# A change to a kernel

A Trainium2 kernel in Tile. Each change is traced through the code before it is run; then its result is given, and at the end why.

## The inputs

From the reference program:

~~~python
kernel_name = 'mk_adj_resnorm_d4_adj_256_1f9602'
~~~

The reference program's inputs, by name, type and shape:

~~~text
x: float32 [4096, 256]
adj: float32 [4096, 4096]
L0_gnn_W: float32 [512, 256]
L0_gnn_b: float32 [256]
L1_gnn_W1: float32 [64, 256]
L1_gnn_W2: float32 [64, 64]
L1_gnn_W3: float32 [64, 256]
L1_gnn_U1: float32 [2, 256, 256]
L1_gnn_U2: float32 [2, 256, 256]
L1_gnn_ln_g: float32 [256]
L1_gnn_ln_b: float32 [256]
L2_gnn_weight: float32 [513, 256]
L2_gnn_bias: float32 [256]
L3_gnn_W: float32 [256, 256]
L3_gnn_b: float32 [256]
~~~

## The kernel

This version passes the check below. Parts that the changes do not touch are left out, as marked.

~~~python
import math
from contextlib import ExitStack
import numpy as np
import concourse.bass as bass
import concourse.tile as tile
from concourse import mybir
from concourse.masks import make_identity
from concourse._compat import with_exitstack
F32 = mybir.dt.float32
I32 = mybir.dt.int32
U8 = mybir.dt.uint8
F8 = mybir.dt.float8e4
U16 = mybir.dt.uint16
BF16 = mybir.dt.bfloat16
F32R = mybir.dt.float32r
AF = mybir.ActivationFunctionType
ALU = mybir.AluOpType
AX = mybir.AxisListType
PSUM = bass.MemoryType.PSUM
DRAM = bass.MemoryType.DRAM
P = 128
D = 256
DA = 64
STEPS = 2
TOP_P = 0.9
LN_EPS = 1e-5
UPPER = -4096
BITS_HI = 0x3F800001
ALL_BITS = 30
NG = 16
PROBES = 5
LATER = (1, 4)
KEPT = 16
MATCHES_LATER = 3
MATCHES = 1
PAD = 8 * MATCHES_LATER
AIM = 0.65
TINY = 1e-18
PER_ONE = 7.0
SLOTS_IN = 9
@with_exitstack
def gnn_stack(ctx, tc, x, adjt, adjn, w0, b0, w1, w2t, w3t, u1t, u2t, ln_g, ln_b, w2, b2, w3, b3, out):
    nc = tc.nc
    N = x.shape[0]
    NT = N // P
    LC = min(512, N)
    NLC = N // LC
    JP = min(8, NT)
    NJP = NT // JP
    J0 = min(4, NT)
    BITS_LO = int(np.array(0.09 / N, np.float32).view(np.int32))
    const = ctx.enter_context(tc.tile_pool(name="const", bufs=1))
    xpool = ctx.enter_context(tc.tile_pool(name="xpool", bufs=1))
    hpool = ctx.enter_context(tc.tile_pool(name="hpool", bufs=1))
    work = ctx.enter_context(tc.tile_pool(name="work", bufs=2))
    dram = ctx.enter_context(tc.tile_pool(name="dram", bufs=1, space=DRAM))
    ps_two = ctx.enter_context(tc.tile_pool(name="ps_two", bufs=1, space=PSUM))
    ps_acc = ctx.enter_context(tc.tile_pool(name="ps_acc", bufs=1, space=PSUM))
    ps_tr = ctx.enter_context(tc.tile_pool(name="ps_tr", bufs=2, space=PSUM))
    ps_lg = ctx.enter_context(tc.tile_pool(name="ps_lg", bufs=2, space=PSUM))
    mm_bank = ps_two.tile([P, 2, D], F32, name="mm_bank")
    acc_bank = ps_two.tile([P, 2, D], F32, name="acc_bank")
    turns = {"mm": 0, "acc": 0}
    def half(bank):
        turns[bank] ^= 1
        return (mm_bank if bank == "mm" else acc_bank)[:, turns[bank], :]
    def load_bcast(pool, src, name):
        t = pool.tile([P, src.shape[0]], F32, name=name)
        nc.scalar.dma_start(t, src[None, :].to_broadcast([P, src.shape[0]]))
        return t
    keys = ExitStack()
    kS = keys.enter_context(tc.tile_pool(name="keys", bufs=1)).tile([P, N], F32R, name="kS")
    ident = const.tile([P, P], F32, name="ident")
    make_identity(nc, ident)
    ones_col = const.tile([P, 1], F32, name="ones_col")
    nc.vector.memset(ones_col, 1.0)
    mhalf = const.tile([P, 1], F32, name="mhalf")
    nc.vector.memset(mhalf, -0.5)
    rs = const.tile([P, NT], F32, name="rs")
    dinv = const.tile([P, NT], F32, name="dinv")
    nef = const.tile([P, NT], F32, name="nef")
    wq_sb = const.tile([P, 2, 2 * DA], F32, name="wq_sb")
    w3t_sb = const.tile([P, 2, 2 * DA], F32, name="w3t_sb")
    x1_d = dram.tile([N, D], F32, name="x1_d")
    x1b_d = dram.tile([N, D], F32, name="x1b_d")
    x2_d = dram.tile([N + P, D], F32, name="x2_d")
    x3_d = dram.tile([N, D], F32, name="x3_d")
    zu_d = dram.tile([N + P, 2 * D], F32, name="zu_d")
    xa_d = dram.tile([N + P, D], F32, name="xa_d")
    xf_d = dram.tile([N, D], F32, name="xf_d")
    list_d = [dram.tile([N + P, 1], I32, name=f"list{n}_d") for n in range(STEPS)]
    adj8_d = [dram.tile([P, NT, P], F8, name=f"adj8_{it}_d") for it in range(NT)]
    h_d = dram.tile([N + P, D], F32, name="h_d")
    k_d = dram.tile([N + P, P], F32, name="k_d")
    blank = const.tile([P, NT], I32, name="blank")
    nc.gpsimd.iota(blank, pattern=[[1, NT]], base=0, channel_multiplier=NT)
    nc.vector.tensor_scalar(blank, blank, P - 1, None, op0=ALU.bitwise_and)
    nc.vector.tensor_scalar(blank, blank, float(N), None, op0=ALU.add)
    def rows(t, it):
        return t[it * P : (it + 1) * P, :]
    def all_rows(t):
        return t.rearrange("(t p) d -> p t d", p=P)
    def load_w(pool, src, name):
        t = pool.tile([P, src.shape[0] // P, src.shape[1]], F32, name=name)
        nc.scalar.dma_start(t, src.rearrange("(c p) o -> p c o", p=P))
        return t
    def adj_piece(pool, src, it, c, tag, jp=JP, bufs=4):
        t = pool.tile([P, jp, P], F32R, tag=tag, name=f"{tag}_{it}_{c}", bufs=bufs)
        nc.gpsimd.dma_start(t, src[it, :, c * jp : (c + 1) * jp, :])
        return t
    def split(up, dst, src, copy=nc.scalar.copy):
        nc.vector.tensor_scalar(up, src.bitcast(I32), UPPER, None, op0=ALU.bitwise_and)
        copy(dst[:, :, :D], up.bitcast(F32))
        nc.vector.tensor_sub(dst[:, :, D:], src, up.bitcast(F32))
    def load_halves(scratch, src, queue, cols=slice(None), ahead=2, copy=nc.scalar.copy):
        xh = hpool.tile([P, NT, 2 * D], F32R, tag="H", name="xh")
        W = J0 * D
        for c in range(NT // J0):
            s = slice(c * J0, (c + 1) * J0)
            t, up = (scratch[:, k * W : (k + 1) * W].rearrange("p (j d) -> p j d", d=D) for k in (c % ahead, ahead + c % 2))
            if queue is None:
                t = src[:, s, :]
            else:
                queue.dma_start(t, all_rows(src)[:, s, cols])
            split(up.bitcast(I32), xh[:, s, :], t, copy)
        return xh
    def adj_matmul(pool, acc, it, halves, piece, each=None):
        for c in range(NJP):
            a = piece(it, c)
            for j in range(JP):
                jt = c * JP + j
                nc.tensor.matmul(acc, a[:, j, :], halves(jt), start=(jt == 0), stop=(jt == NT - 1))
            if each is not None:
                each(c, a)
    def transposed(*srcs):
        n = 2 * len(srcs)
        ps = ps_tr.tile([P, 4, P], F32, tag="tr", name="tr")
        for s, src in enumerate(srcs):
            for c in range(2):
                nc.tensor.transpose(ps[:, 2 * s + c, :], src[:, c * P : (c + 1) * P], ident)
        t = work.tile([P, 4, P], F32, tag="xt", name="xt")
        nc.scalar.copy(t[:, :n, :], ps[:, :n, :])
        return t
    def ln_stats(t):
        st = work.tile([P, 6], F32, tag="bn6", name="bn6")
        nc.vector.bn_stats(st, t)
        mv = work.tile([P, 2], F32, tag="bn2", name="bn2")
        nc.vector.bn_aggr(mv, st)
        ve = work.tile([P, 1], F32, tag="ve", name="ve")
        nc.vector.tensor_scalar(ve, mv[:, 1:2], LN_EPS, None, op0=ALU.add)
        r = work.tile([P, 1], F32, tag="rstd", name="rstd")
        nc.gpsimd.tensor_tensor(r, ve, mhalf, op=ALU.pow)
        return mv, r
    def ln_apply(dst, t, stats):
        mv, r = stats
        nc.vector.tensor_scalar(dst, t, mv[:, 0:1], r, op0=ALU.subtract, op1=ALU.mult)
    def upper(ps):
        up = work.tile([P, P], I32, tag="upk", name="upk", bufs=1)
        nc.vector.tensor_scalar(up, ps.bitcast(I32), UPPER, None, op0=ALU.bitwise_and)
        return up.bitcast(F32)
    def make_keys(xt, dst):
        ps = ps_lg.tile([P, 512], F32, tag="lg", name="k_ps")
        for c in range(2):
            nc.tensor.matmul(ps[:, :P], w3t_sb[:, c, :], xt[:, c, :], start=(c == 0), stop=(c == 1))
        up = upper(ps[:, :P])
        nc.scalar.copy(dst[:DA, :], up[:DA, :])
        nc.vector.tensor_sub(dst[DA:, :], ps[DA:, :P], up[DA:, :])
    with tc.tile_pool(name="l0", bufs=1) as l0, tc.tile_pool(name="l0w", bufs=2) as l0w:
        w1_sb = l0.tile([DA, D], F32, name="w1_sb")
        nc.scalar.dma_start(w1_sb, w1)
        w2t_sb = l0.tile([DA, DA], F32, name="w2t_sb")
        nc.scalar.dma_start(w2t_sb, w2t)
        w0_sb = l0.tile([P, 2, 2 * D], F32, name="w0_sb")
# ... lines 174 to 177 left out
        for c in range(NT // J0):
            t = l0.tile([P, J0, D], F32, tag="in", name="x_in", bufs=SLOTS_IN)
            nc.sync.dma_start(t, all_rows(x)[:, c * J0 : (c + 1) * J0, :])
            x_in.append(t)
        lb_sb = load_bcast(l0, ln_b, "lb_sb")
        b0_sb = load_bcast(l0, b0, "b0_sb")
        for c in range(2):
            ps = half("mm")
            nc.tensor.matmul(ps[:, :DA], w1_sb[:, c * P : (c + 1) * P], w2t_sb, start=True, stop=True)
            for h in range(2):
                nc.scalar.copy(wq_sb[:, c, h * DA : (h + 1) * DA], ps[:, :DA])
        for h in range(2):
            nc.scalar.dma_start(w3t_sb[:, :, h * DA : (h + 1) * DA], w3t.rearrange("(c p) o -> p c o", p=P))
        for t in list_d:
            nc.sync.dma_start(t[:N, :].rearrange("(p k) o -> p (k o)", k=NT), blank)
        x1 = xpool.tile([P, NT, D], F32, tag="X", name="x1")
        y0h = hpool.tile([P, NT, 2 * D], F32R, tag="H", name="y0h")
        deg1 = l0.tile([P, NT], F32, name="deg1")
        ones_bf = l0.tile([P, 1], BF16, name="ones_bf")
        nc.vector.memset(ones_bf, 1.0)
        def l0_weights(it, xt):
            ps = ps_acc.tile([P, 512], F32, tag=("acc", "nef")[it % 2], name="xw_ps")
            for c in range(2):
                nc.tensor.matmul(ps, xt[:, c, :], w0_sb[:, c, :], start=(c == 0), stop=(c == 1))
            up = l0w.tile([P, D], I32, tag="up", name="up")
            nc.vector.tensor_scalar(up, ps[:, :D].bitcast(I32), UPPER, None, op0=ALU.bitwise_and)
            nc.scalar.copy(y0h[:, it, :D], up.bitcast(F32))
            nc.vector.tensor_sub(y0h[:, it, D:], ps[:, :D], up.bitcast(F32))
            nc.vector.tensor_add(x1[:, it, :], ps[:, D:], b0_sb)
        turned = None
        for it in range(NT):
            xt = transposed(x_in[it // J0][:, it % J0, :])
            if turned is not None:
                l0_weights(it - 1, turned)
            turned = xt
        l0_weights(NT - 1, turned)
        def l0_main(it):
            acc = ps_acc.tile([P, 512], F32, tag=("acc", "nef")[it % 2], name="acc")
            a8 = l0.tile([P, NT, P], F8, tag="in", name="a8", bufs=SLOTS_IN)
            for s in (slice(0, NT // 2), slice(NT // 2, NT)):
                nc.gpsimd.dma_start(a8[:, s, :], adjt[it, :, s, :])
                nc.sync.dma_start(adj8_d[it][:, s, :], a8[:, s, :])
            def piece(it, c):
                a = l0w.tile([P, JP, P], F32R, tag="adjt", name="a", bufs=4)
                nc.scalar.copy(a, a8[:, c * JP : (c + 1) * JP, :])
                return a
            adj_matmul(l0w, acc, it, lambda jt: y0h[:, jt, :], piece)
            return acc, column_counts(a8)
        def column_counts(a8):
            pairs = a8.bitcast(U16).rearrange("p j i -> p (j i)")
            W = NT * P // 4
            s = l0w.tile([P, W], U16, tag="sums", name="sums", bufs=1)
            nc.vector.tensor_add(s, pairs[:, :W], pairs[:, W:])
            W //= 2
            nc.vector.tensor_add(s[:, :W], s[:, :W], s[:, W : 2 * W])
            words = s[:, :W].bitcast(I32)
            nc.vector.tensor_scalar(words, words, 3, None, op0=ALU.logical_shift_right)
            while W > P // 2:
                W //= 2
                nc.vector.tensor_add(s[:, :W], s[:, :W], s[:, W : 2 * W])
            counts = l0w.tile([P, P], BF16, tag="counts", name="counts")
            nc.vector.tensor_copy(counts, s[:, :W].bitcast(U8))
            return counts
        def l0_degrees(it, counts):
            pd = half("acc")
            nc.tensor.matmul(pd[:, 0:1], counts, ones_bf, start=True, stop=True)
            deg = l0w.tile([P, 1], I32, tag="deg", name="deg")
            nc.vector.tensor_scalar(deg, pd[:, 0:1], 1.0 / PER_ONE, None, op0=ALU.mult)
            rd = work.tile([P, 1], F32, tag="rdeg", name="rdeg")
            nc.vector.tensor_scalar(rd, deg, 1.0, None, op0=ALU.max)
            nc.vector.reciprocal(rd, rd)
            d1 = deg1[:, it : it + 1]
            nc.vector.tensor_scalar(d1, deg, 1.0, None, op0=ALU.add)
            nc.vector.reciprocal(rs[:, it : it + 1], d1)
            return rd
        def l0_agg(it, acc, rd):
            t = l0w.tile([P, D], F32, tag="agg", name="agg")
            nc.vector.scalar_tensor_tensor(t, acc[:, :D], rd, x1[:, it, :], op0=ALU.mult, op1=ALU.add)
            nc.vector.scalar_tensor_tensor(t, acc[:, D:], rd, t, op0=ALU.mult, op1=ALU.add)
            return t
        def l0_end(it, t):
            xi = l0w.tile([P, D], F32, tag="x0i", name="x0i")
            nc.scalar.dma_start(xi, rows(x, it))
            nc.vector.scalar_tensor_tensor(t, t, 0.0, xi, op0=ALU.max, op1=ALU.add)
            ln_apply(x1[:, it, :], t, ln_stats(t))
            x1b = l0w.tile([P, D], F32, tag="x1b", name="x1b")
            nc.vector.tensor_add(x1b, x1[:, it, :], lb_sb)
            nc.sync.dma_start(rows(x1_d, it), x1[:, it, :])
            nc.sync.dma_start(rows(x1b_d, it), x1b)
        def l0_keys(it):
            make_keys(transposed(x1[:, it, :]), kS[:, it * P : (it + 1) * P])
        acc = None
        for it in range(NT + 1):
            if it >= 1:
                agg = l0_agg(it - 1, acc, l0_degrees(it - 1, counts))
            if it < NT:
                acc, counts = l0_main(it)
            if it >= 3:
                l0_keys(it - 3)
            if it >= 1:
                l0_end(it - 1, agg)
        nc.gpsimd.tensor_tensor(dinv, deg1, mhalf.to_broadcast([P, NT]), op=ALU.pow)
        l0_keys(NT - 2)
        l0_keys(NT - 1)
    with tc.tile_pool(name="l1", bufs=1, reuse_waits="tile") as l1:
        cur = {"late": False, "n": 0, "nef_done": False}
        FIRST = [[range(k * NT // 16, (k + 1) * NT // 16) for k in range(2)]]
        FIRST.append([range(5 * NT // 32, 8 * NT // 32), range(8 * NT // 32, 11 * NT // 32)])
        ones_sq = l1.tile([P, P], F32, name="ones_sq")
        nc.vector.memset(ones_sq, 1.0)
        before = l1.tile([P, P], F32, name="before")
        nc.gpsimd.affine_select(before, ones_sq, pattern=[[1, P]], compare_op=ALU.is_gt, fill=0.0, base=0,
                                channel_multiplier=-1)
        ident_r = l1.tile([P, P], F32R, name="ident_r")
        nc.vector.tensor_copy(ident_r, ident)
        upto = l1.tile([P, PAD], F32, name="upto")
        nc.gpsimd.iota(upto, pattern=[[1, PAD]], base=0, channel_multiplier=0, allow_small_or_imprecise_dtypes=True)
        spare = l1.tile([P, 1], F32, name="spare")
        nc.gpsimd.iota(spare, pattern=[[0, 1]], base=N, channel_multiplier=1, allow_small_or_imprecise_dtypes=True)
        spare0 = l1.tile([P, 1], F32, name="spare0")
        nc.vector.memset(spare0, 0.0)
        ids = l1.tile([P, NT], I32, name="ids")
        nc.gpsimd.iota(ids, pattern=[[P, NT]], base=0, channel_multiplier=1)
        slots_of = [l1.tile([P, NT], I32, name=f"slots{n}") for n in range(STEPS)]
        def load_u(n):
            for name, src in (("u1", u1t), ("u2", u2t)):
                t = l1.tile([P, 2, D], F32, tag=name, name=name)
                nc.scalar.dma_start(t, src[n].rearrange("(c p) o -> p c o", p=P))
                cur[name] = t
        def query(xi, xt=None):
            if xt is None:
                xt = transposed(xi)
            ps = half("mm")
            for c in range(2):
                nc.tensor.matmul(ps[:, :P], wq_sb[:, c, :], xt[:, c, :], start=(c == 0), stop=(c == 1))
            up = upper(ps[:, :P])
            q = [work.tile([P, P], F32R, tag=f"q{k}", name=f"q{k}", bufs=3) for k in range(2)]
            nc.scalar.copy(q[0], up)
            nc.vector.tensor_sub(q[1], ps[:, :P], up)
            return q
        def first_queries(src):
            qs = []
            for i in range(2):
                t = work.tile([P, D], F32, tag="h", name="xq")
                nc.sync.dma_start(t, rows(src, i))
                qs.append(query(t))
            return qs
        def logits_chunk(l, q, c):
            s = slice(c * LC, (c + 1) * LC)
            pl = ps_lg.tile([P, 512], F32, tag="lg", name="lg")
            for k in range(2):
                nc.tensor.matmul(pl[:, :LC], q[k], kS[:, s], start=(k == 0), stop=(k == 1))
            nc.scalar.copy(l[:, s], pl[:, :LC])
        def logits_in(l):
            nc.vector.memset(l[:, N:], -1.0)
            return l
        def small(tag, w=1, dt=F32, bufs=2):
            if cur["late"]:
                return cur["lw"].tile([P, w], dt, tag=tag, name=f"{tag}_l", bufs=2 if w == 1 else 1)
            return work.tile([P, w], dt, tag=tag, name=tag, bufs=bufs)
        GW = max(N // NG, 8)
        ngr = N // GW
        def groups(src, dst, ngr=ngr):
            for g in range(ngr):
                nc.vector.max(dst[:, 8 * g : 8 * g + 8], src[:, g * GW : (g + 1) * GW])
        NQ = 4
        QW = N // NQ
        spare_row = l1.tile([P, 4 * QW], U8, name="spare_row")
        no_e = spare_row[:, 4 * P : 4 * P + QW]
        def sparse(st):
            return cur["n"] == 0 and st["tile"] is not None
# ... lines 349 to 361 left out
        def peak_groups(st):
            st["cand"] = cand = small("cand", 8 * ngr, bufs=1)
            groups(st["e"], cand)
            st["m"] = m = small("m")
            nc.vector.tensor_reduce(m, cand, axis=AX.X, op=ALU.max)
            nc.vector.tensor_scalar(m, m, -1.0, None, op0=ALU.mult)
            st["base"] = None
        def peak(st):
            st["m"] = m = small("m")
            nc.vector.tensor_reduce(m, st["e"][:, :N], axis=AX.X, op=ALU.max)
            nc.vector.tensor_scalar(m, m, -1.0, None, op0=ALU.mult)
# ... lines 373 to 412 left out
        def tops(st, rounds):
            cand = st["cand"]
            W = 8 * rounds
# ... lines 416 to 426 left out
        def pick(st, rounds):
            top, thr, base = st["top"], st["thr"], st["base"]
            W = 8 * rounds
# ... lines 430 to 462 left out
        def whole(st, kept):
            nc.vector.tensor_scalar(kept, kept, 1e-12, None, op0=ALU.max)
            st["sc"] = sc = small("sc")
            nc.vector.reciprocal(sc, kept)
        def flag(st):
            pb = half("mm")
            later = st.get("later")
            if later is None:
                nc.tensor.matmul(pb[:1, 0:1], st["bad"], ones_col, start=True, stop=True)
                st["nb"] = small("nbad", 1, I32)[:1, :]
                nc.scalar.copy(st["nb"], pb[:1, :1])
                return
            nc.tensor.matmul(pb[:, 0:1], ones_sq, st["bad"], start=True, stop=True)
            nc.tensor.matmul(pb[:, 1:2], before, st["bad"], start=True, stop=True)
            sofar, slot = small("sofar"), small("slot")
            nc.vector.tensor_add(sofar, later["base"], pb[:, 0:1])
            i = st["tile"]
            at, rows_i = slots_of[cur["n"]][:, i : i + 1], ids[:, i : i + 1]
            nc.vector.scalar_tensor_tensor(slot, pb[:, 1:2], later["base"], spare, op0=ALU.add, op1=ALU.subtract)
            nc.vector.scalar_tensor_tensor(at, slot, st["bad"], spare, op0=ALU.mult, op1=ALU.add)
            later["base"] = sofar
            if i == NT - 1 and cur["n"] == 0:
                st["to"] = to = small("to_last", 1, I32, 1)
                nc.vector.scalar_tensor_tensor(to, st["bad"], float(P), rows_i, op0=ALU.mult, op1=ALU.add)
            nc.gpsimd.indirect_dma_start(
                out=list_d[cur["n"]], out_offset=bass.IndirectOffsetOnAxis(ap=at, axis=0), in_=rows_i, in_offset=None)
        def bit_by_bit(st):
# ... lines 490 to 515 left out
        def settle(st, loop=False):
# ... lines 517 to 523 left out
            M = 8 * (MATCHES if st["base"] is None else MATCHES_LATER)
# ... lines 525 to 533 left out
            for c in range(NQ):
                q = slice(c * QW, (c + 1) * QW)
                nc.vector.scalar_tensor_tensor(e[:, q], e[:, q], t, e[:, q], op0=ALU.is_ge, op1=ALU.mult,
                                               accum_out=kq[:, c : c + 1])
            kept = small("kept")
            nc.vector.tensor_reduce(kept, kq, axis=AX.X, op=ALU.add)
            whole(st, kept)
        def gather(st, k):
            st["G"][k] = g = cur["w"].tile([P, D], F32, tag="G", name="G", bufs=8)
            nc.gpsimd.indirect_dma_start(
                out=g, out_offset=None, in_=x1_d, in_offset=bass.IndirectOffsetOnAxis(ap=st["at"][:, k : k + 1], axis=0))
        GP = LC // P
        def neighbours(n, i, g, acc_r, pn, xf):
            if g % 2 == 0:
                cur["a8"] = cur["w"].tile([P, 2 * GP, P], F8, tag="adj8", name="adj8", bufs=3)
                nc.sync.dma_start(cur["a8"], adj8_d[i][:, g * GP : (g + 2) * GP, :])
            a = cur["w"].tile([P, GP, P], F32R, tag="adjq", name="adjq", bufs=2)
            nc.scalar.copy(a, cur["a8"][:, g % 2 * GP : (g % 2 + 1) * GP, :])
            for j in range(GP):
                jt = g * GP + j
                nc.tensor.matmul(acc_r, a[:, j, :], xf[:, jt, :], start=(jt == 0), stop=False)
            if g + 1 == NLC:
                nc.tensor.matmul(acc_r, ident_r, xf[:, i, :], start=False, stop=True)
            if pn is not None:
                if g % (NLC // 2) == 0:
                    cur["b8"] = cur["w"].tile([P, NT // 2, P], F8, tag="adjn8", name="adjn8", bufs=2)
                    nc.gpsimd.dma_start(cur["b8"], adjn[i, :, g * GP : g * GP + NT // 2, :])
                k = g % (NLC // 2) * GP
                for j in range(GP):
                    jt = g * GP + j
                    nc.tensor.matmul(pn[:, :P], cur["a8"][:, g % 2 * GP + j, :], cur["b8"][:, k + j, :], start=(jt == 0),
                                     stop=(jt == NT - 1))
        def r_acc(i):
            return ps_acc.tile([P, 512], F32, tag=("acc", "nef")[i % 2 if cur["nef_done"] else 0], name="acc_r", bufs=1)
        def r_end(i, acc_r, pn):
            xf_new = work.tile([P, D], F32, tag="xf_new", name="xf_new", bufs=1)
            nc.scalar.activation(xf_new, acc_r[:, :D], AF.Copy, scale=rs[:, i : i + 1])
            nc.vector.scalar_tensor_tensor(xf_new, acc_r[:, D:], rs[:, i : i + 1], xf_new, op0=ALU.mult, op1=ALU.add)
            if pn is not None:
                junk = spare_row.bitcast(F32)[:, :P]
                nc.vector.scalar_tensor_tensor(junk, pn[:, :P], 1.0, ident, op0=ALU.mult, op1=ALU.mult,
                                               accum_out=nef[:, i : i + 1])
            nc.sync.dma_start(rows(xf_d, i), xf_new)
        def r_product(n, i, xf):
            acc_r, pn = r_acc(i), None
            if n == 0:
                pn = ps_acc.tile([P, 512], F32, tag="nef", name="nef_ps", bufs=1)
            for g in range(NLC):
                neighbours(n, i, g, acc_r, pn, xf)
            r_end(i, acc_r, pn)
        def pieces(n, st, nxt, ops, rs_now=()):
            G = GP
            few = st is not None and sparse(st)
            if st is not None:
                e = st["e"]
                acc_a = half("acc")
                if "xf" not in st:
                    fetch(n, st)
            with_r = st is not None and len(rs_now) > 0
            if with_r:
                i, = rs_now
                acc_r, pn = r_acc(i), None
                if n == 0:
                    pn = ps_acc.tile([P, 512], F32, tag="nef", name="nef_ps", bufs=1)
            ats = {}
            def turn(g):
                ps = ps_tr.tile([P, 4, P], F32, tag="tr", name="at_ps")
                for j in range(G):
                    nc.tensor.transpose(ps[:, j, :], e[:, (g * G + j) * P : (g * G + j + 1) * P], ident)
                at = cur["w"].tile([P, G, P], F32, tag="at", name="at", bufs=2)
                ats[g] = at
                nc.scalar.copy(at[:, :G, :], ps[:, :G, :])
            if st is not None and not few:
                turn(0)
            for g in range(NLC):
                if nxt is not None:
                    logits_chunk(nxt["e"], nxt["q"], g)
                if few:
                    per = KEPT // NLC
                    for k in range(g * per, (g + 1) * per):
                        if k % 4 == 0:
                            dg = cur["w"].tile([P, 4, P], F32, tag="at", name="dg", bufs=2)
                            nc.vector.tensor_mul(dg, ident[:, None, :].to_broadcast([P, 4, P]),
                                                 st["w"][:, k : k + 4, None].to_broadcast([P, 4, P]))
                        nc.tensor.matmul(acc_a, dg[:, k % 4, :], st["G"][k], start=(k == 0), stop=(k == KEPT - 1))
                        if k + 8 < KEPT:
                            gather(st, k + 8)
                elif st is not None:
                    if g + 1 < NLC:
                        turn(g + 1)
                    for j in range(G):
                        jt = g * G + j
                        nc.tensor.matmul(acc_a, ats[g][:, j, :], cur["xa"][:, jt, :], start=(jt == 0),
                                         stop=(jt == NT - 1))
                if with_r:
                    neighbours(n, i, g, acc_r, pn, cur["xf"])
                for f in ops.get(g, ()):
                    f()
            if st is None:
                for i in rs_now:
                    r_product(n, i, cur["xf"])
            else:
                xa_new = work.tile([P, D], F32, tag="xa_new", name="xa_new", bufs=1)
                nc.scalar.activation(xa_new, acc_a, AF.Copy, scale=st["sc"])
                if n + 1 < STEPS:
                    put(xa_d, st, xa_new)
                st["xa"] = xa_new
            if with_r:
                r_end(i, acc_r, pn)
        def put(dst, st, t):
            if "to" in st:
                nc.gpsimd.indirect_dma_start(
                    out=dst, out_offset=bass.IndirectOffsetOnAxis(ap=st["to"][:, 0:1], axis=0), in_=t, in_offset=None)
            else:
                nc.sync.dma_start(rows(dst, st["tile"]), t)
        def fetch(n, st):
            i = st["tile"]
            for key, src in (("xf", xf_d), ("res", h_d if n else x1_d), ("x1", x1b_d)):
                if n == 0 and (key == "x1" or key == "res" and i is not None):
                    continue
                if i is None:
                    st[key] = gathered(src, st, key)
                else:
                    st[key] = work.tile([P, D], F32, tag=key, name=key, bufs=1)
                    nc.sync.dma_start(st[key], rows(src, i))
            if n == 0 and i is not None:
                st["res"] = cur["xa"][:, i, :]
        def gathered(src, st, tag):
            t = work.tile([P, D], F32, tag=tag, name=tag, bufs=1)
            nc.gpsimd.indirect_dma_start(
                out=t, out_offset=None, in_=src[:N, :], in_offset=bass.IndirectOffsetOnAxis(ap=st["from"][:, 0:1], axis=0))
            return t
        def mix(n, st):
# ... lines 667 to 671 left out
            h = work.tile([P, D], F32, tag="h", name="h")
            nc.vector.tensor_add(h, ps, st["res"])
            if n + 1 < STEPS:
# ... lines 675 to 679 left out
                kt = work.tile([P, P], F32, tag="kt", name="kt", bufs=1)
# ... lines 681 to 685 left out
            def s1():
                st["h"] = mix(n, st)
            def s2():
                h = st["h"]
                mv, r = ln_stats(h)
                nc.vector.scalar_tensor_tensor(h, h, mv[:, 0:1], cur["g"], op0=ALU.subtract, op1=ALU.mult)
                nc.vector.scalar_tensor_tensor(h, h, r, st["x1"], op0=ALU.mult, op1=ALU.add)
                ln_apply(h, h, ln_stats(h))
                put(x2_d, st, h)
                if "z" in cur and st["tile"] is None:
                    put(zu_d, st, zu(h))
            return [s1] if n + 1 < STEPS else [s1, s2]
        def z_room(e):
            w = e[:, : 4 * D].rearrange("p (c o) -> p c o", c=2)
            for k in range(2):
                nc.sync.dma_start(w[:, :, k * D : (k + 1) * D],
                                  w2[(1 - k) * D : (2 - k) * D, :].rearrange("(c p) o -> p c o", p=P))
            cur["z"] = {"w": w, "x": e[:, 4 * D : 8 * D].rearrange("p (k o) -> p k o", o=D),
                        "out": e[:, 8 * D : 16 * D].rearrange("p (k o) -> p k o", o=2 * D), "n": 0}
        def zu(x):
            z = cur["z"]
            xt = transposed(x)
            ps = ps_acc.tile([P, 512], F32, tag=("acc", "nef")[z["n"] % 2], name="zu_ps", bufs=1)
            for c in range(2):
                nc.tensor.matmul(ps, xt[:, c, :], z["w"][:, c, :], start=(c == 0), stop=(c == 1))
            out = z["out"][:, z["n"] % 4, :]
            z["n"] += 1
            nc.scalar.copy(out, ps)
            return out
        def zu_tile(i):
            x = cur["z"]["x"][:, i % 4, :]
            nc.sync.dma_start(x, rows(x2_d, i))
            nc.sync.dma_start(rows(zu_d, i), zu(x))
        def take_rows(n, slots, e):
            st = {"tile": None, "e": logits_in(e)}
            st["to"] = to = small("to", 1, I32)
            nc.sync.dma_start(to, list_d[n][slots, :])
            st["from"] = fr = small("from", 1, I32)
            nc.vector.tensor_scalar(fr, to, float(N - 1), None, op0=ALU.min)
            return st, gathered(xa_d if n else x1_d, st, "xf_new")
        def all_logits(st, q):
            for c in range(NLC):
                logits_chunk(st["e"], q, c)
        def put_off(n, k, e, later):
            base = work.tile([P, 1], F32, tag="base", name="base", bufs=2)
# ... lines 731 to 752 left out
        def left_over(n, e, later):
            count = work.tile([P, 1], I32, tag="count_l", name="count_l", bufs=1)
# ... lines 755 to 770 left out
        def run_step(n, es):
# ... lines 772 to 775 left out
            def advance(job):
                cur["late"] = True
                st = next(job["stages"], "end")
                cur["late"] = False
                if st == "end":
                    return True
                if st is not None:
                    job["st"] = st
                return False
# ... lines 785 to 801 left out
            for i in range(-2, NT):
# ... lines 803 to 815 left out
                def at(g, f, *args):
                    ops.setdefault(g, []).append(lambda: f(*args))
# ... lines 818 to 852 left out
                if i in starts:
                    k = starts[i]
                    if len(jobs) > (i == NT - 2):
                        last = finish(jobs.pop(0), last)
                    e = es[NT % 2] if k + 1 == LATER[n] else es[2]
                    jobs.append({"stages": put_off(n, k, e, later)})
                    if i < NT - 2:
                        advance(jobs[-1])
            if n == 0:
# ... lines 862 to 864 left out
                last = []
                cur["late"] = True
                fetch(n, jobs[0]["st"])
                cur["late"] = False
                cur["nef_done"] = True
                for i in range(FIRST[1][0][0]):
                    r_product(1, i, cur["next"])
            todo = []
            if n > 0:
                z_room(es[1 - NT % 2])
                todo = [lambda i=i: zu_tile(i) for i in range(NT)]
            for k, job in enumerate(jobs):
                if k + 1 < len(jobs):
                    last = finish(job, last, beside=todo[: NT // 2])
                    todo = todo[NT // 2 :]
                else:
                    last = finish(job, last, todo)
            for fs in last:
# ... lines 883 to 886 left out
        for n in range(STEPS):
            cur["n"] = n
            with tc.tile_pool(name=f"step{n}", bufs=2, reuse_waits="tile") as cur["w"], \
                    tc.tile_pool(name=f"late{n}", bufs=1, reuse_waits="tile") as cur["lw"]:
                es = [cur["w"].tile([P, N + PAD], F32, tag=f"e{k}", name="e", bufs=1) for k in range(2 + n)]
# ... lines 892 to 895 left out
                else:
# ... lines 897 to 899 left out
                    for c in range(NLC):
                        s = slice(c * GP, (c + 1) * GP)
                        nc.sync.dma_start(k_rows[:, s, :], all_rows(k_d[:N, :])[:, s, :])
                        ps = ps_tr.tile([P, 4, P], F32, tag="tr", name="kt_ps")
                        for j in range(GP):
                            nc.tensor.transpose(ps[:, j, :], k_rows[:, c * GP + j, :], ident)
                        k = kS[:, c * LC : (c + 1) * LC].rearrange("p (j d) -> p j d", d=P)
                        (nc.vector.tensor_copy if c % 2 else nc.scalar.copy)(k, ps[:, :GP, :])
                    cur["xf"] = cur.pop("next")
                    cur["xa"] = xa = xpool.tile([P, NT, D], F32, tag="X", name="xa")
                    for c in range(NJP):
                        s = slice(c * JP, (c + 1) * JP)
                        nc.scalar.dma_start(xa[:, s, :], all_rows(xa_d[:N, :])[:, s, :])
                load_u(n)
                run_step(n, es)
    keys.close()
    with tc.tile_pool(name="l23", bufs=1, reuse_waits="tile") as l23:
        def piece(it, c):
            a8 = l23.tile([P, JP, P], F8, tag="a8", name="a8", bufs=5)
            nc.sync.dma_start(a8, adj8_d[it][:, c * JP : (c + 1) * JP, :])
            a = l23.tile([P, JP, P], F32R, tag="adjt", name="a", bufs=4)
            nc.scalar.copy(a, a8)
            return a
        ahead = [piece(0, c) for c in range(NJP)]
        zh = load_halves(l23.tile([P, 4 * J0 * D], F32, name="scratch"), zu_d[:N, :], nc.sync, slice(0, D))
        w2e_sb = load_bcast(l23, w2[2 * D, :], "w2e_sb")
        b2_sb = load_bcast(l23, b2, "b2_sb")
        w3_sb = load_w(l23, w3, "w3_sb")
        b3_sb = load_bcast(l23, b3, "b3_sb")
        yh = [pool.tile([P, NT // 2, 2 * D], F32R, tag="X", name=f"yh{k}") for k, pool in enumerate((xpool, l23))]
        def y_halves(jt):
            return yh[2 * jt // NT][:, jt % (NT // 2), :]
        def main(it, halves):
            acc = ps_acc.tile([P, 512], F32, tag=("acc", "nef")[it % 2], name="acc")
            adj_matmul(l23, acc, it, halves, lambda it, c: ahead.pop(0) if ahead else piece(it, c))
            return acc
        def l2_end(it, acc):
            nn = l23.tile([P, D], F32, tag="agg", name="agg", bufs=2)
            nc.scalar.copy(nn, acc[:, :D])
            nc.vector.tensor_add(nn, nn, acc[:, D:])
            xi = l23.tile([P, D], F32, tag="res", name="x2i", bufs=2)
            nc.sync.dma_start(xi, rows(x2_d, it))
            u = l23.tile([P, D], F32, tag="u", name="u", bufs=2)
            nc.sync.dma_start(u, rows(zu_d, it)[:, D:])
            nc.vector.tensor_add(xi, xi, b2_sb)
            nc.vector.tensor_add(u, u, xi)
            t = l23.tile([P, D], F32, tag="t", name="t", bufs=2)
            nc.vector.scalar_tensor_tensor(t, w2e_sb, nef[:, it : it + 1], nn, op0=ALU.mult, op1=ALU.add)
            nc.vector.tensor_add(t, t, u)
            x3 = l23.tile([P, D], F32, tag="h", name="x3", bufs=3)
            ln_apply(x3, t, ln_stats(t))
            nc.sync.dma_start(rows(x3_d, it), x3)
            return x3
        def l2_y(it, x3):
            xt = transposed(x3)
            ps = half("mm")
            for c in range(2):
                nc.tensor.matmul(ps, xt[:, c, :], w3_sb[:, c, :], start=(c == 0), stop=(c == 1))
            y = l23.tile([P, 1, D], F32, tag="y", name="y", bufs=2)
            nc.scalar.activation(y[:, 0, :], ps, AF.Copy, scale=dinv[:, it : it + 1])
            up = l23.tile([P, 1, D], I32, tag="up", name="up", bufs=2)
            split(up, y_halves(it)[:, None, :], y)
        def l3_end(it, acc):
            x3 = l23.tile([P, D], F32, tag="res", name="x3i", bufs=2)
            nc.sync.dma_start(x3, rows(x3_d, it))
            a = l23.tile([P, D], F32, tag="agg", name="agg", bufs=2)
            d = dinv[:, it : it + 1]
            nc.scalar.activation(a, acc[:, :D], AF.Copy, scale=d)
            own = y_halves(it).bitcast(F32)
            for part in (own[:, :D], own[:, D:], acc[:, D:]):
                nc.vector.scalar_tensor_tensor(a, part, d, a, op0=ALU.mult, op1=ALU.add)
            nc.vector.tensor_add(a, a, b3_sb)
            nc.vector.scalar_tensor_tensor(a, a, 0.0, x3, op0=ALU.max, op1=ALU.add)
            o = l23.tile([P, D], F32, tag="h", name="o", bufs=3)
            ln_apply(o, a, ln_stats(a))
            nc.sync.dma_start(rows(out, it), o)
        done = []
        for it in range(NT):
            acc = main(it, lambda jt: zh[:, jt, :])
            if it > 1:
                l2_y(it - 2, done.pop(0))
            if it > 0:
                done.append(l2_end(it - 1, last))
            last = acc
        l2_y(NT - 2, done.pop(0))
        l2_y(NT - 1, l2_end(NT - 1, last))
        for it in range(NT):
            acc = main(it, y_halves)
            if it > 0:
                l3_end(it - 1, last)
            last = acc
        l3_end(NT - 1, last)
def kernel(x, adj, L0_gnn_W, L0_gnn_b, L1_gnn_W1, L1_gnn_W2, L1_gnn_W3, L1_gnn_U1, L1_gnn_U2,
# ... lines 993 to 1019 left out
    for name, a in ins.items():
        a = np.ascontiguousarray(a)
        arrays[f"in_{name}"] = a
        args.append(nc.dram_tensor(f"in_{name}", a.shape, mybir.dt.from_np(a.dtype), kind="ExternalInput").ap())
    out = nc.dram_tensor("out", (n, D), F32, kind="ExternalOutput").ap()
# ... lines 1025 to 1029 left out
~~~

## The check

Each version is built for the chip and then run in the instruction-level simulator with its race detector on. The run must end, and the outputs must be finite and agree with the reference within bounds. A version can fail by a data race, a semaphore race, a deadlock, NaN or inf, wrong values, a read of memory that it has not written, or a refusal by the build. The simulator fills memory that was never written with NaN and refuses most reads of bytes that still belong to an earlier tile. Tile gives a tile its slot at its first write; tiles of one tag take their slots in the order in which the code first writes them, while other ready work may be reordered; a deadlock over slots is found when the kernel is built. The race detector takes semaphore waits and drains, with what follows from them, as order. Queue order serves between TensorE's matmuls and transposes, except in the row-tile case below; on another engine it does not order a compute instruction's write after an earlier compute instruction's read, whatever the distance. It also counts as data races, when nothing orders them, two engines on one PSUM bank and 32-partition quadrant, reads included; two matmuls from different row tiles of one tiling mode into one bank and quadrant; and two Pool instructions in which different Q7 cores both read or both write the same 16 partitions, the cores being counted from each operand's start partition. A wait on an engine's compute instruction covers its earlier compute instructions. Most reads of SBUF or PSUM bytes last written under another tensor's name are refused, padding included.

## Change 1, to the kernel above

~~~diff
--- before.py
+++ after.py
@@ -74,6 +74,8 @@
     make_identity(nc, ident)
     ones_col = const.tile([P, 1], F32, name="ones_col")
     nc.vector.memset(ones_col, 1.0)
+    ones_bf = const.tile([P, 1], BF16, name="ones_bf")
+    nc.vector.memset(ones_bf, 1.0)
     mhalf = const.tile([P, 1], F32, name="mhalf")
     nc.vector.memset(mhalf, -0.5)
     rs = const.tile([P, NT], F32, name="rs")
@@ -90,6 +92,7 @@
     xf_d = dram.tile([N, D], F32, name="xf_d")
     list_d = [dram.tile([N + P, 1], I32, name=f"list{n}_d") for n in range(STEPS)]
     adj8_d = [dram.tile([P, NT, P], F8, name=f"adj8_{it}_d") for it in range(NT)]
+    adjn8_d = [dram.tile([P, NT, P], F8, name=f"adjn8_{it}_d") for it in range(NT)]
     h_d = dram.tile([N + P, D], F32, name="h_d")
     k_d = dram.tile([N + P, P], F32, name="k_d")
     blank = const.tile([P, NT], I32, name="blank")
@@ -165,6 +168,21 @@
         up = upper(ps[:, :P])
         nc.scalar.copy(dst[:DA, :], up[:DA, :])
         nc.vector.tensor_sub(dst[DA:, :], ps[DA:, :P], up[DA:, :])
+    def column_counts(pool, a8):
+        pairs = a8.bitcast(U16).rearrange("p j i -> p (j i)")
+        W = NT * P // 4
+        s = pool.tile([P, W], U16, tag="sums", name="sums", bufs=1)
+        nc.vector.tensor_add(s, pairs[:, :W], pairs[:, W:])
+        W //= 2
+        nc.vector.tensor_add(s[:, :W], s[:, :W], s[:, W : 2 * W])
+        words = s[:, :W].bitcast(I32)
+        nc.vector.tensor_scalar(words, words, 3, None, op0=ALU.logical_shift_right)
+        while W > P // 2:
+            W //= 2
+            nc.vector.tensor_add(s[:, :W], s[:, :W], s[:, W : 2 * W])
+        counts = pool.tile([P, P], BF16, tag="counts", name="counts", bufs=2)
+        nc.vector.tensor_copy(counts, s[:, :W].bitcast(U8))
+        return counts
     with tc.tile_pool(name="l0", bufs=1) as l0, tc.tile_pool(name="l0w", bufs=2) as l0w:
         w1_sb = l0.tile([DA, D], F32, name="w1_sb")
         nc.scalar.dma_start(w1_sb, w1)
@@ -193,8 +211,6 @@
         x1 = xpool.tile([P, NT, D], F32, tag="X", name="x1")
         y0h = hpool.tile([P, NT, 2 * D], F32R, tag="H", name="y0h")
         deg1 = l0.tile([P, NT], F32, name="deg1")
-        ones_bf = l0.tile([P, 1], BF16, name="ones_bf")
-        nc.vector.memset(ones_bf, 1.0)
         def l0_weights(it, xt):
             ps = ps_acc.tile([P, 512], F32, tag=("acc", "nef")[it % 2], name="xw_ps")
             for c in range(2):
@@ -222,22 +238,7 @@
                 nc.scalar.copy(a, a8[:, c * JP : (c + 1) * JP, :])
                 return a
             adj_matmul(l0w, acc, it, lambda jt: y0h[:, jt, :], piece)
-            return acc, column_counts(a8)
-        def column_counts(a8):
-            pairs = a8.bitcast(U16).rearrange("p j i -> p (j i)")
-            W = NT * P // 4
-            s = l0w.tile([P, W], U16, tag="sums", name="sums", bufs=1)
-            nc.vector.tensor_add(s, pairs[:, :W], pairs[:, W:])
-            W //= 2
-            nc.vector.tensor_add(s[:, :W], s[:, :W], s[:, W : 2 * W])
-            words = s[:, :W].bitcast(I32)
-            nc.vector.tensor_scalar(words, words, 3, None, op0=ALU.logical_shift_right)
-            while W > P // 2:
-                W //= 2
-                nc.vector.tensor_add(s[:, :W], s[:, :W], s[:, W : 2 * W])
-            counts = l0w.tile([P, P], BF16, tag="counts", name="counts")
-            nc.vector.tensor_copy(counts, s[:, :W].bitcast(U8))
-            return counts
+            return acc, column_counts(l0w, a8)
         def l0_degrees(it, counts):
             pd = half("acc")
             nc.tensor.matmul(pd[:, 0:1], counts, ones_bf, start=True, stop=True)
@@ -280,12 +281,12 @@
         l0_keys(NT - 2)
         l0_keys(NT - 1)
     with tc.tile_pool(name="l1", bufs=1, reuse_waits="tile") as l1:
-        cur = {"late": False, "n": 0, "nef_done": False}
+        cur = {"late": False, "n": 0}
         FIRST = [[range(k * NT // 16, (k + 1) * NT // 16) for k in range(2)]]
         FIRST.append([range(5 * NT // 32, 8 * NT // 32), range(8 * NT // 32, 11 * NT // 32)])
-        ones_sq = l1.tile([P, P], F32, name="ones_sq")
+        ones_sq = l1.tile([P, P], BF16, name="ones_sq")
         nc.vector.memset(ones_sq, 1.0)
-        before = l1.tile([P, P], F32, name="before")
+        before = l1.tile([P, P], BF16, name="before")
         nc.gpsimd.affine_select(before, ones_sq, pattern=[[1, P]], compare_op=ALU.is_gt, fill=0.0, base=0,
                                 channel_multiplier=-1)
         ident_r = l1.tile([P, P], F32R, name="ident_r")
@@ -472,8 +473,10 @@
                 st["nb"] = small("nbad", 1, I32)[:1, :]
                 nc.scalar.copy(st["nb"], pb[:1, :1])
                 return
-            nc.tensor.matmul(pb[:, 0:1], ones_sq, st["bad"], start=True, stop=True)
-            nc.tensor.matmul(pb[:, 1:2], before, st["bad"], start=True, stop=True)
+            bad = small("bad16", 1, BF16)
+            nc.vector.tensor_copy(bad, st["bad"])
+            nc.tensor.matmul(pb[:, 0:1], ones_sq, bad, start=True, stop=True)
+            nc.tensor.matmul(pb[:, 1:2], before, bad, start=True, stop=True)
             sofar, slot = small("sofar"), small("slot")
             nc.vector.tensor_add(sofar, later["base"], pb[:, 0:1])
             i = st["tile"]
@@ -543,7 +546,7 @@
             nc.gpsimd.indirect_dma_start(
                 out=g, out_offset=None, in_=x1_d, in_offset=bass.IndirectOffsetOnAxis(ap=st["at"][:, k : k + 1], axis=0))
         GP = LC // P
-        def neighbours(n, i, g, acc_r, pn, xf):
+        def neighbours(n, i, g, acc_r, edges, xf):
             if g % 2 == 0:
                 cur["a8"] = cur["w"].tile([P, 2 * GP, P], F8, tag="adj8", name="adj8", bufs=3)
                 nc.sync.dma_start(cur["a8"], adj8_d[i][:, g * GP : (g + 2) * GP, :])
@@ -554,33 +557,28 @@
                 nc.tensor.matmul(acc_r, a[:, j, :], xf[:, jt, :], start=(jt == 0), stop=False)
             if g + 1 == NLC:
                 nc.tensor.matmul(acc_r, ident_r, xf[:, i, :], start=False, stop=True)
-            if pn is not None:
-                if g % (NLC // 2) == 0:
-                    cur["b8"] = cur["w"].tile([P, NT // 2, P], F8, tag="adjn8", name="adjn8", bufs=2)
-                    nc.gpsimd.dma_start(cur["b8"], adjn[i, :, g * GP : g * GP + NT // 2, :])
-                k = g % (NLC // 2) * GP
-                for j in range(GP):
-                    jt = g * GP + j
-                    nc.tensor.matmul(pn[:, :P], cur["a8"][:, g % 2 * GP + j, :], cur["b8"][:, k + j, :], start=(jt == 0),
-                                     stop=(jt == NT - 1))
+            if edges and g % (NLC // 2) == 0:
+                half = slice(g * GP, g * GP + NT // 2)
+                t = cur["w"].tile([P, NT // 2, P], F8, tag="adjn8", name="adjn8", bufs=2)
+                nc.gpsimd.dma_start(t, adjn[i, :, half, :])
+                keep_edges(adjn8_d[i][:, half, :], t)
+        def keep_edges(dst=None, src=None):
+            if "edges" in cur:
+                nc.sync.dma_start(*cur.pop("edges"))
+            if dst is not None:
+                cur["edges"] = dst, src
         def r_acc(i):
-            return ps_acc.tile([P, 512], F32, tag=("acc", "nef")[i % 2 if cur["nef_done"] else 0], name="acc_r", bufs=1)
-        def r_end(i, acc_r, pn):
+            return ps_acc.tile([P, 512], F32, tag=("acc", "nef")[i % 2], name="acc_r", bufs=1)
+        def r_end(i, acc_r):
             xf_new = work.tile([P, D], F32, tag="xf_new", name="xf_new", bufs=1)
             nc.scalar.activation(xf_new, acc_r[:, :D], AF.Copy, scale=rs[:, i : i + 1])
             nc.vector.scalar_tensor_tensor(xf_new, acc_r[:, D:], rs[:, i : i + 1], xf_new, op0=ALU.mult, op1=ALU.add)
-            if pn is not None:
-                junk = spare_row.bitcast(F32)[:, :P]
-                nc.vector.scalar_tensor_tensor(junk, pn[:, :P], 1.0, ident, op0=ALU.mult, op1=ALU.mult,
-                                               accum_out=nef[:, i : i + 1])
             nc.sync.dma_start(rows(xf_d, i), xf_new)
         def r_product(n, i, xf):
-            acc_r, pn = r_acc(i), None
-            if n == 0:
-                pn = ps_acc.tile([P, 512], F32, tag="nef", name="nef_ps", bufs=1)
+            acc_r = r_acc(i)
             for g in range(NLC):
-                neighbours(n, i, g, acc_r, pn, xf)
-            r_end(i, acc_r, pn)
+                neighbours(n, i, g, acc_r, n == 0, xf)
+            r_end(i, acc_r)
         def pieces(n, st, nxt, ops, rs_now=()):
             G = GP
             few = st is not None and sparse(st)
@@ -592,9 +590,7 @@
             with_r = st is not None and len(rs_now) > 0
             if with_r:
                 i, = rs_now
-                acc_r, pn = r_acc(i), None
-                if n == 0:
-                    pn = ps_acc.tile([P, 512], F32, tag="nef", name="nef_ps", bufs=1)
+                acc_r = r_acc(i)
             ats = {}
             def turn(g):
                 ps = ps_tr.tile([P, 4, P], F32, tag="tr", name="at_ps")
@@ -626,7 +622,7 @@
                         nc.tensor.matmul(acc_a, ats[g][:, j, :], cur["xa"][:, jt, :], start=(jt == 0),
                                          stop=(jt == NT - 1))
                 if with_r:
-                    neighbours(n, i, g, acc_r, pn, cur["xf"])
+                    neighbours(n, i, g, acc_r, n == 0, cur["xf"])
                 for f in ops.get(g, ()):
                     f()
             if st is None:
@@ -639,7 +635,7 @@
                     put(xa_d, st, xa_new)
                 st["xa"] = xa_new
             if with_r:
-                r_end(i, acc_r, pn)
+                r_end(i, acc_r)
         def put(dst, st, t):
             if "to" in st:
                 nc.gpsimd.indirect_dma_start(
@@ -866,7 +862,7 @@
                 cur["late"] = True
                 fetch(n, jobs[0]["st"])
                 cur["late"] = False
-                cur["nef_done"] = True
+                keep_edges()
                 for i in range(FIRST[1][0][0]):
                     r_product(1, i, cur["next"])
             todo = []
@@ -914,24 +910,41 @@
                 run_step(n, es)
     keys.close()
     with tc.tile_pool(name="l23", bufs=1, reuse_waits="tile") as l23:
-        def piece(it, c):
+        def piece(it, c, edges=False):
             a8 = l23.tile([P, JP, P], F8, tag="a8", name="a8", bufs=5)
             nc.sync.dma_start(a8, adj8_d[it][:, c * JP : (c + 1) * JP, :])
+            if edges:
+                both(it, c, a8)
             a = l23.tile([P, JP, P], F32R, tag="adjt", name="a", bufs=4)
             nc.scalar.copy(a, a8)
             return a
-        ahead = [piece(0, c) for c in range(NJP)]
-        zh = load_halves(l23.tile([P, 4 * J0 * D], F32, name="scratch"), zu_d[:N, :], nc.sync, slice(0, D))
+        def edge_row(it):
+            b8 = l23.tile([P, NT, P], F8, tag="b8", name="b8", bufs=2)
+            nc.sync.dma_start(b8, adjn8_d[it])
+            return b8
+        def both(it, c, a8):
+            b = edge_rows[it][:, c * JP : (c + 1) * JP, :].bitcast(I32)
+            nc.vector.tensor_tensor(b, b, a8.bitcast(I32), op=ALU.bitwise_and)
+        def edge_count(it):
+            counts = column_counts(l23, edge_rows.pop(it))
+            ps = half("acc")
+            nc.tensor.matmul(ps[:, 0:1], counts, ones_bf, start=True, stop=True)
+            n = l23.tile([P, 1], I32, tag="edges", name="edges", bufs=2)
+            nc.vector.tensor_scalar(n, ps[:, 0:1], 1.0 / PER_ONE, None, op0=ALU.mult)
+            nc.vector.tensor_copy(nef[:, it : it + 1], n)
+        edge_rows = {0: edge_row(0), 1: edge_row(1)}
+        ahead = [piece(0, c, True) for c in range(NJP)]
+        zh = load_halves(l23.tile([P, NT * D], F32, tag="X", name="scratch"), zu_d[:N, :], nc.sync, slice(0, D))
+        yh = [pool.tile([P, NT // 2, 2 * D], F32R, tag="X", name=f"yh{k}") for k, pool in enumerate((xpool, l23))]
         w2e_sb = load_bcast(l23, w2[2 * D, :], "w2e_sb")
         b2_sb = load_bcast(l23, b2, "b2_sb")
         w3_sb = load_w(l23, w3, "w3_sb")
         b3_sb = load_bcast(l23, b3, "b3_sb")
-        yh = [pool.tile([P, NT // 2, 2 * D], F32R, tag="X", name=f"yh{k}") for k, pool in enumerate((xpool, l23))]
         def y_halves(jt):
             return yh[2 * jt // NT][:, jt % (NT // 2), :]
-        def main(it, halves):
+        def main(it, halves, edges=False):
             acc = ps_acc.tile([P, 512], F32, tag=("acc", "nef")[it % 2], name="acc")
-            adj_matmul(l23, acc, it, halves, lambda it, c: ahead.pop(0) if ahead else piece(it, c))
+            adj_matmul(l23, acc, it, halves, lambda it, c: ahead.pop(0) if ahead else piece(it, c, edges))
             return acc
         def l2_end(it, acc):
             nn = l23.tile([P, D], F32, tag="agg", name="agg", bufs=2)
@@ -941,8 +954,8 @@
             nc.sync.dma_start(xi, rows(x2_d, it))
             u = l23.tile([P, D], F32, tag="u", name="u", bufs=2)
             nc.sync.dma_start(u, rows(zu_d, it)[:, D:])
-            nc.vector.tensor_add(xi, xi, b2_sb)
-            nc.vector.tensor_add(u, u, xi)
+            nc.gpsimd.tensor_add(xi, xi, b2_sb)
+            nc.gpsimd.tensor_add(u, u, xi)
             t = l23.tile([P, D], F32, tag="t", name="t", bufs=2)
             nc.vector.scalar_tensor_tensor(t, w2e_sb, nef[:, it : it + 1], nn, op0=ALU.mult, op1=ALU.add)
             nc.vector.tensor_add(t, t, u)
@@ -975,7 +988,10 @@
             nc.sync.dma_start(rows(out, it), o)
         done = []
         for it in range(NT):
-            acc = main(it, lambda jt: zh[:, jt, :])
+            acc = main(it, lambda jt: zh[:, jt, :], True)
+            edge_count(it)
+            if it + 2 < NT:
+                edge_rows[it + 2] = edge_row(it + 2)
             if it > 1:
                 l2_y(it - 2, done.pop(0))
             if it > 0:
~~~

### Trace

**Step 1. The hunks in order.**
- const: `ones_bf` [P,1] BF16 moves from `l0` to `const`.
- dram: 32 new tiles `adjn8_{it}_d`, [P, NT, P] F8.
- `column_counts` moves out of `l0` and takes a pool (tags `sums` bufs=1, `counts` bufs=2).
- l1: `nef_done` goes; `ones_sq` and `before` become BF16.
- `flag`: new BF16 tile `bad16` is the moving operand of both matmuls.
- `neighbours`: the `pn` matmuls go; `adjn8` tiles are stored to DRAM through `keep_edges`, one tile late.
- `r_acc`: tags `acc`/`nef` alternate by `i % 2`. `r_end` drops the diagonal extraction into `nef`.
- `run_step`: `keep_edges()` replaces the `nef_done` assignment.
- l23: `piece` may AND into `b8` (bufs=2); `edge_count` writes `nef`; `scratch` becomes [P, NT*D] with tag `X`, shared with `yh1`.
- `l2_end`: two adds move to GpSimd.

The sizes below use N=4096, NT=32, JP=8, NJP=4, LC=512, NLC=8, GP=4. The constants fit this: `spare_row` has 4*QW = N bytes.

**Step 2. Is the new count the same quantity?** The old `pn[i,k]` was the sum over j of `a8[j,i]*b8[j,k]`, and the multiply by `ident` kept the diagonal, the sum of `a8[j,i]*b8[j,i]`. With entries 0 or 1 that is the number of positions where both are set. The fp8 one is 0x38, so a bytewise AND gives 0x38 or 0. `PER_ONE = 7.0` agrees with 0x38 >> 3 = 7. The lines of `kernel` that build `adjn` are left out. As the product was an edge count over F8 adjacency, nothing printed gives it another value.

**Step 3. Does `column_counts` overflow on the new input?** The pairs are 2048 U16 wide. The first add (W=1024) makes bytes at most 112, the second (W=512) at most 224. The shift by 3 makes 28 at most, and no bits cross bytes because the low three are zero. W goes 512, 256, 128, 64: three more adds, at most 224. U16 sums stay under 65536, exact in fp32. The BF16 copy of integers up to 224 is exact. The matmul sums at most 28672, exact in fp32 PSUM. The scaling by 1/7 into I32 is the same instruction as in `l0_degrees`, and `tensor_copy(nef[:, it : it + 1], n)` converts it to F32. Values agree.

**Step 4. The delayed store.** At (i=0, g=0), t0 is loaded and pending. At g=4, t1 is loaded, t0's store is issued, and t1 becomes pending. At (i=1, g=0), t2 needs the slot of t0. Is every accessor of t0 already traced? Its store was issued when t1 was recorded, so the release depends only on earlier instructions. A middle trip has the same form: tile k waits for the store of k-2, issued at k-1. The last tile (i=31, g=4) is flushed by `keep_edges()`, in step 0 with pool `cur["w"]` open. That call stands where `nef_done` became True, so the step-0 products had to be finished there. Both halves, 0:16 and 16:32, of every `adjn8_d` are written before `edge_row` reads them. The local name `half` shadows the function only inside `neighbours`, which never calls it.

**Step 5. PSUM tags.** Before, step 0 held `acc` for `acc_r` and `nef` for `pn`. Now product i takes one, and `r_end` reads it before product i+2 claims that tag. In `pieces`, `r_acc(i)` is paired with the `r_end` of the same call. The flushed path runs `r_product(1, 0..4)` alternately, as before. No cycle of slots arises in the printed lines.

**Step 6. BF16 in `flag`.** Both operands of each matmul are BF16. `bad` holds 0 or 1, and `ones_sq` and `before` hold 0 or 1, so counts up to 128 are exact. The second `start=True` clears the bank's bits, but column 0 is complete and its data stays. The other branch uses `ones_col` with the F32 `bad`, also a matched pair. Left-out users of `ones_sq` or `before`, if any, are not judged.

**Step 7. l23 row tiles.** `edge_rows` starts with 0 and 1. `ahead` runs `both(0, c, a8)` for c=0..3, covering j 0..31. At it=0 `main` only pops `ahead`; `edge_count(0)` pops row 0; `edge_row(2)` takes its slot. At it=1 `piece(1, c, True)` finds row 1. At it=29 row 31 is made; at 30 and 31 none is. Could the sync queue lock? `edge_row(it+2)` waits for DVE work that needs the a8 loads and the b8 load of row `it`, issued earlier. No cycle. In the second loop `edges` is False.

The AND works on 4-byte views of SBUF tiles of equal shape [P,8,32], both starting in partition 0, so the two-quadrant hang does not arise. `a8` is only read, by DVE and ScalarE. The AND needs raw bits, and the Trainium skill (DVE scalar operands and raw-bit mode) states bitwise operations are exact on the 32-bit lane.

**Step 8. `edge_count` in PSUM.** `half("acc")` has no open accumulation in l23: `main` uses the `ps_acc` pool, and `l2_y` uses `mm_bank`. Successive `acc_bank` halves share a bank, but both are views of one tile, so PE write against DVE read is tracked by bank. `nef[:, it]` is written in trip `it` and read by `l2_end(it)` in trip it+1, or after the loop for 31.

**Step 9. Shared tag `X`.** `scratch` is 32*256*4 = 32768 bytes; `yh1` is 16*512*4 = 32768. `load_halves` uses offsets k*W for k up to 3, so 4096 of 8192 floats, inside. All accessors of `scratch` precede the first write of `yh1`, at `l2_y(16)`. Before the second loop reads `yh1`, `split` has written both halves of each row in it, under its own name. `yh0` is in `xpool` as before.

**Step 10. Space.** l23 loses 16384 bytes of scratch and gains 8192 (`b8`), 2048 (`sums`), 512 (`counts`) and small tiles: smaller. l1 loses 512 bytes; `bad16` and `ones_bf` add tens of bytes. The full total depends on left-out tags, and growth elsewhere is negligible.

**Step 11. GpSimd adds.** `xi`, `b2_sb`, `u` are SBUF F32 from partition 0, legal for GpSimd. Each Q7 core reads and writes its own 16 partitions in both adds. The dependency through `xi` and the following DVE add on `u` are visible tile accesses and get semaphores. The elementwise path computes in fp32, as the skill's GPSIMD page says, so values match.

**Step 12. Removed writer of `spare_row`.** `junk` covered bytes 0..511; `no_e` covers 512..1535. They do not overlap, so no printed reader depended on `junk`.

**Step 13. Weighing.** No fault was reached. The riskiest new access is the read of `adjn8_d[31]`, whose last half is stored only by the flush; `keep_edges()` in `run_step` closes it. Remaining doubt lies in left-out users of the retyped constants and the exact space total. The forecast is a pass.

Verdict before the run: it passes the check (chance of passing: 87 in 100).

### Result

The version passed the check. It also gave the right result on a Trainium2 chip.

## Why change 1 passed

A near version was refused by the build:

~~~text
AssertionError: tensor_tensor on nc.gpsimd: bitwise_and on dt.int32 tiles has no Pool-engine integer datapath (neuron-cc: NCC_EBIR039 "Integer operation bitwise_and with dtype int32 not supported on Pool engine"); the 32-bit integer ops there are add, subtract, mult, divide and pow; the bit-vector ops and bypass run on nc.vector.tensor_tensor, mod and abs_max on neither engine's tensor_tensor
  line 1042, in kernel: gnn_stack(tc, *args, out)
  line 936, in gnn_stack: ahead = [piece(0, c, True) for c in range(NJP)]
  line 917, in piece: both(it, c, a8)
  line 927, in both: nc.gpsimd.tensor_tensor(b, b, a8.bitcast(I32), op=ALU.bitwise_and)
~~~

From that version to this one:

~~~diff
--- before.py
+++ after.py
@@ -921,9 +921,9 @@
         def edge_row(it):
             b8 = l23.tile([P, NT, P], F8, tag="b8", name="b8", bufs=2)
-            nc.scalar.dma_start(b8, adjn8_d[it])
+            nc.sync.dma_start(b8, adjn8_d[it])
             return b8
         def both(it, c, a8):
             b = edge_rows[it][:, c * JP : (c + 1) * JP, :].bitcast(I32)
-            nc.gpsimd.tensor_tensor(b, b, a8.bitcast(I32), op=ALU.bitwise_and)
+            nc.vector.tensor_tensor(b, b, a8.bitcast(I32), op=ALU.bitwise_and)
         def edge_count(it):
             counts = column_counts(l23, edge_rows.pop(it))
@@ -935,10 +935,10 @@
         edge_rows = {0: edge_row(0), 1: edge_row(1)}
         ahead = [piece(0, c, True) for c in range(NJP)]
-        zh = load_halves(l23.tile([P, 4 * J0 * D], F32, name="scratch"), zu_d[:N, :], nc.sync, slice(0, D))
+        zh = load_halves(l23.tile([P, NT * D], F32, tag="X", name="scratch"), zu_d[:N, :], nc.sync, slice(0, D))
+        yh = [pool.tile([P, NT // 2, 2 * D], F32R, tag="X", name=f"yh{k}") for k, pool in enumerate((xpool, l23))]
         w2e_sb = load_bcast(l23, w2[2 * D, :], "w2e_sb")
         b2_sb = load_bcast(l23, b2, "b2_sb")
         w3_sb = load_w(l23, w3, "w3_sb")
         b3_sb = load_bcast(l23, b3, "b3_sb")
-        yh = [pool.tile([P, NT // 2, 2 * D], F32R, tag="X", name=f"yh{k}") for k, pool in enumerate((xpool, l23))]
         def y_halves(jt):
             return yh[2 * jt // NT][:, jt % (NT // 2), :]
@@ -955,6 +955,6 @@
             u = l23.tile([P, D], F32, tag="u", name="u", bufs=2)
             nc.sync.dma_start(u, rows(zu_d, it)[:, D:])
-            nc.vector.tensor_add(xi, xi, b2_sb)
-            nc.vector.tensor_add(u, u, xi)
+            nc.gpsimd.tensor_add(xi, xi, b2_sb)
+            nc.gpsimd.tensor_add(u, u, xi)
             t = l23.tile([P, D], F32, tag="t", name="t", bufs=2)
             nc.vector.scalar_tensor_tensor(t, w2e_sb, nef[:, it : it + 1], nn, op0=ALU.mult, op1=ALU.add)
~~~

The easiest place to break was the engine of the new AND. `both` combines two F8 tiles through I32 views, and `nc.vector.tensor_tensor(b, b, a8.bitcast(I32), op=ALU.bitwise_and)` puts it on VectorE. The Trainium skill's page on DVE scalar operands and raw-bit mode says AND is exact there on the 32-bit lane. The near version issued the same operands as `nc.gpsimd.tensor_tensor`. Its message names that call and says that Pool has no integer datapath for `bitwise_and` on int32. The deciding rule, that for `tensor_tensor` on int32 tiles the bit-vector ops run on the vector engine and not on Pool, comes from the message.

The adds moved the other way, `nc.gpsimd.tensor_add(xi, xi, b2_sb)` and the one into `u`, are F32 arithmetic on SBUF tiles, which this build accepted.

The values hold too. A byte of the AND is 56 or 0. Four summed give 224, shifted by 3 give 28, and three more doublings give 224, so no byte overflows. The sum over 128 partitions is at most 28672, scaled by 1/7. The last edge tile reaches DRAM through the bare `keep_edges()`.

The queue of `edge_row`, the `scratch` shape and the place of `yh` also differ. The message blames none of them, and their effect alone is not run. The simulator check and a chip run both gave the right result.

The trace in hindsight. Step 7 decided it: it placed the AND on DVE, with I32 views of [P,8,32] and the raw-bit rule. Steps 3, 4 and 11 closed the counts, the delayed store and the GpSimd adds. The arithmetic recounts: 28672 = 224 × 128, `scratch` is 32768 bytes against 16384 before, and `no_e` is bytes 512 to 1535.

Step 2 rested on the unprinted building of `adjn`, step 4 inferred from the place of `nef_done` that the step-0 products were finished, and step 10 lacked the total. The pass settles these doubts for this version, and any left-out users of `ones_sq` or `before`. Step 13 named the flush as the riskiest access; the near run failed at the AND's engine instead.

To carry over. When a change adds or moves an elementwise operation between VectorE and GpSimd, check the pair of operation and dtype against that engine: F32 adds were accepted on Pool here, while an int32 `bitwise_and` had to be on the vector engine.
